# A change to a kernel

A Trainium2 kernel in raw Bass. Each change is traced through the code before it is run; then its result is given, and at the end why.

## The inputs

From the reference program:

~~~python
kernel_name = 'mk_xattn_ffn_d1_seqx_r2_a4c3f5'
~~~

The reference program's inputs, by name, type and shape:

~~~text
x: float32 [16, 256, 512]
ctx_768: float32 [16, 256, 384]
L0_xattn_ln1_g: float32 [512]
L0_xattn_ln1_b: float32 [512]
L0_xattn_ln2_g: float32 [384]
L0_xattn_ln2_b: float32 [384]
L0_xattn_Wq: float32 [512, 512]
L0_xattn_bq: float32 [512]
L0_xattn_Wk: float32 [384, 512]
L0_xattn_bk: float32 [512]
L0_xattn_Wv: float32 [384, 512]
L0_xattn_bv: float32 [512]
L0_xattn_Wo: float32 [512, 512]
L0_xattn_bo: float32 [512]
L0_ffn_fast_b: float32 [16, 16]
L0_ffn_w_fc: float32 [2048, 512]
L0_ffn_w_proj: float32 [512, 2048]
L0_ffn_u: float32 [2048, 16]
L0_ffn_v: float32 [16, 512]
L0_ffn_gate: float32 []
~~~

## The kernel

This version passes the check below. Parts that the changes do not touch are left out, as marked.

~~~python
from contextlib import ExitStack
import concourse.bass as bass
from concourse import mybir
P = 128
ALU = mybir.AluOpType
ACT = mybir.ActivationFunctionType
F32 = mybir.dt.float32
F32R = mybir.dt.float32r
BF16 = mybir.dt.bfloat16
FP16 = mybir.dt.float16
AX_X = mybir.AxisListType.X
HI, LO = 0, 1
STEP = 2.0 ** -24
EPS = 1e-5
TILES = 4
TOK = TILES * P
# ... lines 17 to 24 left out
BODY = [("L", 0)] + ATTENTION[8:]
# ... lines 26 to 34 left out
def on_act(unit):
    return unit[0] != "a"
def n_full(b, unit):
    return count(b, unit)
def n_act(b, unit):
    return count(b, unit, on_act)
def n_dve(b, unit):
    return count(b, unit)
def bank_of(b, unit):
    n = unit_list(b).index(unit)
    if b >= 0:
        return f"G{n % 2}"
    if n >= 8:
        return ("G0", "H0", "G1", "H1")[n % 4]
    return f"G{(n if n < 4 else n + 1) % 2}"
def bank_before(b, unit):
    seq, bank = unit_list(b), bank_of(b, unit)
    for u in reversed(seq[:seq.index(unit)]):
        if bank_of(b, u) == bank:
            return b, u
    if b < 0:
        return None
    for u in reversed(unit_list(b - 1)):
        if bank_of(b - 1, u) == bank:
            return b - 1, u
BODY_ORDER = {
# ... lines 61 to 67 stand in the diff
        "hi:3 n2:1 n2:2 s:1 hi:4 s:2 pT:0 up:5 n2:3 s:3 up:6 hi:5 pT:1 up:7 hi:6 w:0 w:1 w:2 up:8 hi:7 nx0+ up:9 hi:8 "
        "nx1+ hi:9 nx2+ xmove:8 xmove:13 up:10 xmove:10 xmove:12 xmove:14 xmove:9 up:11 xmove:15 hi:10 xmove:11 nx3+ "
        "hi:11 up:12 nc0+ xhi0 up:13 xhi1 xhi2 hi:12 hi:13 up:14 up:15 hi:14 xhi3 nc1+ hi:15 nc2+ nc3+ "
    ).split(),
    "dve": (
        "n1raw0 L:0 n1raw1 n1raw2 n1lo0 out01 sq:0 n1raw3 n1lo1 out23 lo:0 n1lo2 n1lo3 outsum01 sq:1 sq:2 n2raw0 t:0 "
        "outsum23 n2raw1 lo:1 n2lo0 n2lo1 lo:2 sq:3 n2raw2 t:1 t:2 n2lo2 s:0 s:1 sq:4 lo:3 s:2 n2:0 n2:1 sq:5 lo:4 "
        "n2:2 pT:0 s:3 sq:6 n2:3 pT:1 lo:5 xs01+ xs23+ w:0 w:1 lo:6 sq:7 w:2 a:0 a:1 lo:7 nX0 cs01+ sq:8 nX1 a:2 sq:9 "
        "a:3 nX2 nX3 lo:8 sq:10 cs23+ lo:9 sq:11 lo:10 xraw0 xraw1 lo:11 sq:12 xraw2 sq:13 xlo0 lo:12 lo:13 xlo1 xlo2 "
        "sq:14 sq:15 xraw3 lo:14 xlo3 lo:15 "
    ).split(),
    "pool": (
        "residual xs23+ a:0 a:1 a:2 a:3 cs23+ x32:0 x32:1 x32:2 x32:3 "
    ).split(),
}
FIRST_ORDER = {
    "pe": (
        "up:3 down:0 up:4 down:1 up:5 down:2 t:0 t:1 t:2 up:6 down:3 up:7 s:0 s:1 up:8 s:2 down:4 pT:0 s:3 up:9 pT:1 "
        "down:5 w:0 w:1 w:2 down:6 a:0 a:1 a:2 a:3 up:10 down:7 down:8 up:11 up:12 down:9 down:10 up:13 up:14 down:11 "
        "down:12 up:15 down:13 "
    ).split(),
    "act": (
        "up:2 n1hi0 hi:2 n1hi1 up:3 n1hi2 up:4 hi:3 n1hi3 t:0 t:1 up:5 n2hi0 n2hi1 n2hi2 t:2 hi:4 n2:0 up:6 hi:5 n2:1 "
        "n2:2 s:0 s:1 n2:3 s:2 up:7 pT:0 s:3 hi:6 pT:1 up:8 w:0 w:1 w:2 hi:7 hi:8 up:9 up:10 nx0+ nx1+ hi:9 nx2+ "
        "xmove:13 xmove:8 up:11 hi:10 nx3+ xmove:15 xmove:9 xmove:14 up:12 hi:11 xmove:11 xmove:10 xmove:12 hi:12 "
        "up:13 nc0+ nc1+ xhi0 hi:13 up:14 xhi1 hi:14 xhi2 xhi3 up:15 nc2+ hi:15 nc3+ "
    ).split(),
    "dve": (
        "n1raw0 sq:2 n1raw1 n1lo0 n1raw2 n1raw3 lo:2 sq:3 sq:4 n1lo1 n1lo2 n1lo3 t:0 lo:3 n2raw0 t:1 sq:5 n2raw1 "
        "n2lo0 n2raw2 t:2 n2lo1 lo:4 n2lo2 s:0 n2:0 lo:5 n2:1 s:1 n2:2 xs01+ s:2 sq:6 n2:3 pT:0 s:3 sq:7 lo:6 pT:1 "
        "sq:8 w:0 xs23+ w:1 w:2 cs01+ a:0 a:1 lo:7 lo:8 a:2 nX0 nX1 a:3 sq:9 sq:10 nX2 nX3 lo:9 lo:10 sq:11 cs23+ "
        "lo:11 sq:12 lo:12 sq:13 xraw0 xraw1 xlo0 xraw2 lo:13 sq:14 xraw3 lo:14 xlo1 xlo2 xlo3 sq:15 lo:15 "
    ).split(),
    "pool": (
        "residual xs23+ a:0 a:1 a:2 a:3 cs23+ x32:0 x32:1 x32:2 x32:3 "
    ).split(),
# ... lines 104 to 119 stand in the diff
def step(word):
    kind, _, n = word.partition(":")
    return (kind, int(n)) if n else kind
def body_words(b):
    return FIRST_ORDER if b == 0 else LAST_ORDER if b == GROUPS - 1 else BODY_ORDER
def body_steps(b, engine):
    return [step(word) for word in body_words(b)[engine] if not (word[-1] == "+" and b == GROUPS - 2)]
def moved_by_act(b, kind):
# ... lines 128 to 135 stand in the diff
        "wqT:0 wqT:1 vecs wqT:2 wqT:3 bq:0 wkT:0 wkT:1 wkT:2 M:0 M:1 turn:0 turn:1 wvT:0 turn:2 turn:3 n1T:0 wvT:1 "
# ... lines 137 to 144 stand in the diff
        "wvT:1 abs:8 store:2 M:2 n1T:0 abs:9 n1T:1 nx2 store:3 store:4 abs:10 wvT:2 store:5 wvo:0 nx3 abs:12 n1T:2 "
        "nc0 abs:13 wvo:1 n1T:3 nc1 abs:14 store:6 abs:16 wvo:2 store:7 store:8 n2T:0 n2T:1 nc2 abs:17 abs:18 nc3 "
        "store:9 store:10 n2T:2 M:3 n2T:3 store:11 abs:20 store:12 abs:21 abs:22 store:13 uhi t:0 fb:0 store:14 t:1 "
        "abs:24 abs:25 store:15 t:2 store:16 n2:0 store:17 abs:26 n2:1 n2:2 n2:3 s:0 s:1 store:18 s:2 pT:0 store:19 "
        "store:20 store:21 s:3 pT:1 ut:0 ut:1 abs:28 abs:29 store:22 abs:30 w:0 w:1 w:2 ut:2 nx0+ ut:3 store:23 nx1+ "
        "store:24 nx2+ diag nx3+ store:25 x:0 store:26 store:27 store:28 x:1 x:2 x:3 B.L:0 store:29 B.up:0 nc0+ nc1+ "
        "nc2+ B.hi:0 B.up:1 sprow_out store:30 B.hi:1 store:31 nc3+ "
    ).split(),
    "dve": (
        "wqT:1 bqacc abs:3 bq:0 wkT:0 wkT:1 invert:0 wkT:2 xs01 xs23 abs:7 round:0 round:1 M:0 round:2 round:3 "
        "invert:1 M:1 round:4 round:5 round:6 coacc M:2 round:7 cs01 n1T:0 n1T:1 cs23 abs:11 abs:15 invert:2 round:8 "
        "wvo:0 round:9 n1T:2 round:10 n1T:3 round:11 wvo:1 invert:3 round:12 wvo:2 n2T:0 round:13 n2T:1 co:0 round:14 "
        "round:15 residual:0 abs:19 n2T:2 M:3 n2T:3 invert:4 residual:1 round:16 uprep round:17 round:18 round:19 "
# ... lines 158 to 164 stand in the diff
    ).split(),
}
def prologue_steps(engine):
    steps = []
    for word in PROLOGUE[engine]:
        b = 0 if word.startswith("B.") else -1
        kind, _, n = word.removeprefix("B.").partition(":")
        if kind in JOB_KINDS:
            steps.append((b, ("job", JOBS.index((kind, int(n))))))
        else:
            steps.append((b, step(word.removeprefix("B."))))
    return steps
JOB_KINDS = ("wqT", "wkT", "M", "bq", "wvT", "wvo", "co", "fb")
JOBS = [(word.partition(":")[0], int(word.partition(":")[2])) for word in PROLOGUE["pe"]
        if word.partition(":")[0] in JOB_KINDS]
def mk_xattn_ffn(nc, x, ctx_768, ln1_g, ln1_b, ln2_g, ln2_b, Wq, bq, Wk, bk, Wv, bv, Wo, bo,
                 fast_b, w_fc, w_proj, u, v, gate, out):
    NB, S, D = x.shape
    DC = ctx_768.shape[2]
    E = Wq.shape[1]
    HID = w_fc.shape[0]
    RK = fast_b.shape[0]
    KD, KC, KE = D // P, DC // P, E // P
    NG = NB * S // TOK
    assert S == 256 and D == 512 and E == 512 and HID == NFF * P and RK == 16 and NG == GROUPS
    SM = float(E) ** -0.5
# ... lines 191 to 193 left out
    with ExitStack() as stack:
        def sb(name, shape, dt=F32, where=stack):
            return where.enter_context(nc.sbuf_tensor(name, shape, dt))
        def sem(name):
            return stack.enter_context(nc.semaphore(name))
# ... lines 199 to 214 left out
        xst = sb("xst", [P, TILES, 6])
        xmv = sb("xmv", [P, TILES, 2])
        xrs = sb("xrs", [P, TILES])
        xnm = sb("xnm", [P, TILES])
        cst = sb("cst", [P, TILES, 6])
        cmv = sb("cmv", [P, TILES, 2])
        crs = sb("crs", [P, TILES])
        cnm = sb("cnm", [P, TILES])
        mhalf = sb("mhalf", [P, TILES])
        spare = sb("spare", [P, 1])
        nst = sb("nst", [P, TILES, 6])
        nmv = sb("nmv", [P, TILES, 2])
        nrs = sb("nrs", [P, TILES])
        rowmax = sb("rowmax", [P, TILES])
        nmax = sb("nmax", [P, TILES])
        rowsum = sb("rowsum", [P, TILES])
        rinv = sb("rinv", [P, TILES])
        LINE = 2048
        sb("up_to_a_line", [P, (-nc.sbuf_base % LINE) // 4])
        fcT = sb("fcT", [P, KD, HID], F32R)
# ... lines 235 to 241 left out
        uT = sb("uT", [P, HID], F32R)
        FB = sb("FB", [P, KD, P], F32R)
        tstack = sb("tstack", [P, TOK], F32R)
        sprow = sb("sprow", [P, D])
        crow = sb("crow", [P, D])
        ctxb = sb("ctxb", [P, TILES, DC])
        xb = sb("xb", [P, TILES, D])
        with ExitStack() as below_both:
            x_rows = sb("x_rows", [P, TILES, D], F32, below_both)
        pbuf = sb("pbuf", [P, TILES, S])
        nrm = sb("nrm", [P, 2, D])
        x2a = sb("x2a", [P, TILES, D])
        bqrow = crow[:, :]
        absj = sprow[:, :].bitcast(BF16).rearrange("p (a d) -> p a d", a=2)
# ... lines 256 to 280 left out
        hi16_of = [None, under("odd_hi16", [P, KD, TOK], FP16)]
        odd = sb("odd_group", [P, 2, KD, TOK], F32R)
        x_blocks = under("x_blocks", [P, 4, TILES, KD, 32])
        n2T_raw = under("n2T_halves", [P, 2, KC, TOK])
        n2T = sb("n2T", [P, 2, KC, TOK], F32R)
        n1_blocks = under("n1_blocks", [P, 4, TILES, KD, 32])
        tT = sb("tT", [P, 2, KC, TOK], F32R)
        n2_blocks = under("n2_blocks", [P, 4, TILES, KC, 32])
        n1_rows = under("n1_rows", [P, TILES, D])
        pT = sb("pT", [P, 2, 2, 2, S], F32R)
        raw_of[0] = under("even_halves", [P, 2, KD, TOK])
        hi16_of[0] = under("even_hi16", [P, KD, TOK], FP16)
        even = sb("even_group", [P, 2, KD, TOK], F32R)
        group_of = [even, odd]
        rbuf = sb("rbuf", [P, 2, TOK])
        qbuf = sb("qbuf", [P, 2, 2, TOK], F32R)
        x2b = sb("x2b", [P, TILES, D])
        x2 = [x2a, x2b]
        Wo_s = x2a
        banks = {n: stack.enter_context(nc.psum_tensor(n, [P, 512], F32))
# ... lines 301 to 312 left out
        ring_in = [sem(f"ring{i}_in") for i in range(8)]
# ... lines 314 to 328 left out
        ut_stored = sem("ut_stored")
# ... lines 330 to 332 left out
        unit_act = sem("unit_act")
        unit_dve = sem("unit_dve")
# ... lines 335 to 345 left out
        xhi32_made = sem("xnT_hi_made_for_the_low_rank_passes")
        MOVES = 16 * 16
        res_made = sem("residual_made")
        up_full = sem("up_full")
# ... lines 350 to 357 left out
        HALVES = (slice(0, D // 2), slice(D // 2, D))
# ... lines 359 to 376 left out
        fc16 = fcT[:, :, :].bitcast(BF16).rearrange("p k (n h) -> p k n h", h=2)[:, :, :, 1]
        def xhi32(g, k):
            return group_of[(g + 1) % 2 if k < 2 else g % 2][:, HI, 2 + k % 2, :]
# ... lines 380 to 384 left out
        def piece_place(j):
            if j < NFF:
                return fcT[:, :, j * P:(j + 1) * P]
# ... lines 388 to 397 left out
        def piece_bank(j):
            return banks[f"O{j % 4}"][:, :].rearrange("p (k n) -> p k n", k=4)
        @block.sync
        def _(sp):
# ... lines 402 to 426 left out
            def early_load(kind, n):
                if kind == "Wq":
                    sp.dma_start(Wq_s[:, n, :], Wq[n * P:(n + 1) * P, :]).then_inc(wq_in[n], 16)
                elif kind == "Wk":
                    sp.dma_start(Wk_s[:, n, :], Wk[n * P:(n + 1) * P, :]).then_inc(wk_in[n], 16)
                elif kind == "x":
                    sp.dma_start(xb[:, :, :].rearrange("p (c t) d -> p c (t d)", c=2), x_in[0]).then_inc(x_in_s, 16)
                elif kind == "ctx":
                    sp.dma_start(ctxb[:, :, :].rearrange("p (c t) d -> p c (t d)", c=2), ctx_in[0]
                                 ).then_inc(ctx_in_s, 16)
                elif kind == "ring":
# ... lines 438 to 440 left out
                elif kind == "bqrow":
                    sp.wait_ge(rows_cleared, 1)
                    sp.dma_start(bqrow[0:1, :], bq.rearrange("(a d) -> a d", a=1)).then_inc(bq_in, 16)
                elif kind == "Wv":
                    sp.dma_start(Wv_s[:, :, :], Wv.rearrange("(c p) e -> p c e", p=P)).then_inc(wv_in, 16)
                elif kind == "bo":
                    sp.wait_ge(rows_cleared, 2)
                    sp.dma_start(borow[0:1, :], bo.rearrange("(a d) -> a d", a=1)).then_inc(bo_in, 16)
                elif kind == "lowrank":
# ... lines 450 to 485 left out
            for n, cols in enumerate(HALVES):
                sp.wait_ge(last_added, n + 1)
                sp.dma_start(out_v[NG - 1, 1][:, D + cols.start:D + cols.stop], x2[1][:, 3, cols]).then_inc(stored, 16)
            sp.wait_ge(stored, 32 * (NG - 1) + 16 * (TILES + 1))
        @block.gpsimd
        def _(pool):
            nc.gpsimd.memset(ident[:, :], 0.0).then_inc(pool_own, 1)
            pool.wait_ge(pool_own, 1)
            nc.gpsimd.affine_select(out=ident[:, :], in_=ident[:, :], compare_op=ALU.not_equal, fill=1.0, base=0,
                                    pattern=[[-1, P]], channel_multiplier=1).then_inc(ident_made, 1)
            nc.gpsimd.memset(ones[:, :], 1.0).then_inc(ones_made, 1)
            nc.gpsimd.memset(mhalf[:, :], -0.5).then_inc(pool_own, 1)
            pool.wait_ge(ident_made, 1)
            nc.gpsimd.tensor_copy(identh[:, :], ident[:, :]).then_inc(identh_made, 1)
            for row in (bqrow, borow):
                nc.gpsimd.memset(row, 0.0).then_inc(rows_cleared, 1)
            pool.wait_ge(pool_own, 2)
            done = {"n": 2}
            def plink(ins):
                done["n"] += 1
                ins.then_inc(pool_own, 1)
                pool.wait_ge(pool_own, done["n"])
            def steps(b, todo, odd=None):
                g = b + 1
                par = 0 if b < 0 else (odd + 1) % 2 if odd is not None else (b + 1) % 2
                for st in todo:
                    roots = {"xs23": (0, xrs[:, :], xnm[:, :]), "cs23": (1, crs[:, :], cnm[:, :]),
                             "xs23+": (2, xrs[:, :], xnm[:, :]), "cs23+": (3, crs[:, :], cnm[:, :])}
                    if st in roots:
                        n, var, minus = roots[st]
                        pool.wait_ge(in_var_made, 2 * g + n + 1)
                        plink(nc.gpsimd.tensor_tensor(var, var, mhalf[:, :], ALU.pow))
                        nc.gpsimd.tensor_tensor(minus, minus, var, ALU.mult).then_inc(in_rstd_made, 1)
# ... lines 519 to 529 stand in the diff
                        nc.gpsimd.tensor_tensor(nrs[:, t:t + 1], nrs[:, t:t + 1], mhalf[:, 0:1], ALU.pow
                                                ).then_inc(rstd_made, 1)
                    elif st == "tb":
                        pool.wait_ge(job_dve, job_count(JOBS.index(("bq", 0)), "dve"))
                        for m in range(KC):
                            pool.wait_ge(wk_in[m], 16)
                            nc.gpsimd.tensor_tensor(x2a[:, m, :], Wk_s[:, m, :], x2a[:, KC, :], ALU.mult
                                                    ).then_inc(tb_products, 1)
                    elif st[0] == "scale":
                        j = st[1]
                        for engine, done_by in (("act", abs_done), ("dve", abs_by_dve)):
                            if sums_by(engine, 4 * j + 4):
                                pool.wait_ge(done_by, sums_by(engine, 4 * j + 4))
                        if j < 4:
                            sc = scf[:, 4 * j:4 * j + 4]
                            nc.gpsimd.tensor_scalar(sc, asum[:, j, :], 1.0 / D, EPS, ALU.mult, ALU.max
                                                    ).then_inc(scales_made, 1)
                        else:
                            sc = spc[:, j - 4:j - 3]
                            plink(nc.gpsimd.tensor_tensor(psum4[:, 0:2], asum[:, j, 0:2], asum[:, j, 2:4], ALU.add))
                            plink(nc.gpsimd.tensor_tensor(psum4[:, 2:3], psum4[:, 0:1], psum4[:, 1:2], ALU.add))
                            nc.gpsimd.tensor_scalar(sc, psum4[:, 2:3], 1.0 / HID, EPS, ALU.mult, ALU.max
                                                    ).then_inc(scales_made, 1)
                    elif st == "residual" or st[0] == "residual":
                        pool.wait_ge(x_in_s, 16 * (g + 1))
                        if b < 0:
# ... lines 556 to 563 left out
                        for t in range(TILES) if st == "residual" else st[1:]:
# ... lines 565 to 571 left out
        def _(act):
# ... lines 573 to 577 left out
            def job(n):
# ... lines 579 to 581 left out
                bank = banks[f"H{n % 2}"]
# ... lines 583 to 589 left out
                elif kind == "M":
                    act.wait_ge(vcols_made, 1)
                    nc.scalar.activation(M[:, HI, c, :], bank[:, 0:DC], ACT.Copy, scale=g1c[:, c:c + 1]
                                         ).then_inc(job_act, 1)
                elif kind == "wvo":
                    act.wait_ge(vcols_made, 1)
                    nc.scalar.activation(Wvo[:, HI, c, :], bank[:, :], ACT.Copy, scale=g2c[:, c:c + 1]
                                         ).then_inc(job_act, 1)
                elif kind == "fb":
                    nc.scalar.activation(FBp[:, :, :, HI, :], fb_of(bank), ACT.Copy).then_inc(job_act, 1)
            def unit(b, un):
# ... lines 601 to 603 left out
                bank = banks[bank_of(b, un)]
                wide = bank[:, :].rearrange("p (k n) -> p k n", k=4)
                cols = slice(t * P, (t + 1) * P)
                if kind == "s":
                    if un == ("s", 0) and not (b <= 0):
                        act.wait_ge(y_added, 4 * b)
                    act.wait_ge(unit_dve, n_dve(b, un))
                    nc.scalar.activation(pbuf[:, t, :], bank[:, 0:S], ACT.Exp, bias=nmax[:, t:t + 1], scale=SM,
                                         accum_out=rowsum[:, t:t + 1]).then_inc(unit_act, 1)
                    return
                act.wait_ge(unit_full, n_full(b, un))
                if kind == "x":
                    nc.scalar.activation(hi16_of[0][:, :, cols], wide, ACT.Copy).then_inc(unit_act, 1)
                elif kind == "L":
                    nc.scalar.activation(tstack[:, :], bank[:, :], ACT.Copy).then_inc(unit_act, 1)
                elif kind == "n1T":
                    if b < 0 and t == 0:
                        job_read(act, JOBS.index(("wkT", KC - 1)))
                    nc.scalar.activation(group_of[0][:, HI, :, cols], wide, ACT.Copy).then_inc(unit_act, 1)
                elif kind == "n2T":
                    if b < 0 and t == 0:
                        act.wait_ge(tb_products, KC)
                    nc.scalar.activation(n2T[:, HI, :, cols], wide[:, 0:KC, :], ACT.Copy).then_inc(unit_act, 1)
                elif kind == "t":
                    if b < 0 and t == 0:
                        act.wait_ge(tb_made, KC)
                    nc.scalar.activation(tT[:, HI, t, :], bank[:, :], ACT.Identity, bias=tbias[:, t:t + 1]
                                         ).then_inc(unit_act, 1)
                elif kind == "w":
                    nc.scalar.activation(tT[:, HI, t, :], bank[:, :], ACT.Copy).then_inc(unit_act, 1)
                elif kind == "pT":
                    nc.scalar.activation(pT[:, HI, t, :, :], bank[:, :].rearrange("p (j q) -> p j q", j=2),
                                         ACT.Copy).then_inc(unit_act, 1)
            def steps(b, todo, odd=None):
                for st in todo:
                    kind, j = st if isinstance(st, tuple) else (st, None)
                    if kind in ("x", "L", "n1T", "n2T", "t", "s", "w", "pT", "a"):
                        unit(b, st)
                    elif kind == "up":
                        act.wait_ge(up_full, NFF * b + j + 1)
# ... lines 644 to 647 left out
                        nc.scalar.activation(rbuf[:, j % 2, :], banks[f"H{j % 2}"][:, :], ACT.Relu,
                                             scale=scf[:, j:j + 1]).then_inc(relu_made, 1)
                    elif kind == "hi":
# ... lines 651 to 655 left out
                        nc.scalar.activation(squares(b, j)[:, HI, :], rbuf[:, j % 2, :], ACT.Copy
# ... lines 657 to 667 left out
                    elif kind[:4] == "n1hi":
                        k = int(kind[4])
                        raw, halves = raw_of[(b + 1) % 2], group_of[(b + 1) % 2]
                        act.wait_ge(n1raw_made, KD * b + k + 1)
                        nc.scalar.activation(halves[:, HI, k, :], raw[:, LO, k, :], ACT.Copy).then_inc(n1hi_made, 1)
                    elif kind[:4] == "n2hi":
                        k = int(kind[4])
                        act.wait_ge(n2raw_made, KC * b + k + 1)
                        nc.scalar.activation(n2T[:, HI, k, :], n2T_raw[:, LO, k, :], ACT.Copy).then_inc(n2Thi_made, 1)
                    elif kind[:3] == "xhi":
                        k = int(kind[3])
                        act.wait_ge(xraw_made, KD * b + k + 1)
                        nc.scalar.activation(hi16_of[(b + 1) % 2][:, k, :], raw_of[(b + 1) % 2][:, LO, k, :], ACT.Copy
# ... lines 681 to 691 left out
                    elif kind == "n2":
# ... lines 693 to 695 left out
                        nc.scalar.activation(group_of[(b + 1) % 2][:, HI, j, 0:DC], ctxb[:, j, :], ACT.Copy
# ... lines 697 to 715 left out
                    elif kind == "vecs":
                        act.wait_ge(vrows_turned, 1)
                        nc.scalar.activation(vcols[:, :], banks["G1"][:, 0:NV], ACT.Copy).then_inc(vcols_made, 1)
                    elif kind == "g2":
                        act.wait_ge(g2_full, 1)
                        nc.scalar.activation(g2row, banks["G0"][:, 0:DC], ACT.Copy).then_inc(g2_made, 1)
                    elif kind == "uhi":
                        act.wait_ge(u_scaled, 1)
                        nc.scalar.activation(unat4[:, :, :, HI, :].bitcast(F32R), u4, ACT.Copy).then_inc(uhi_made, 1)
# ... lines 725 to 730 left out
                    elif kind == "sprow_out":
                        act.wait_ge(sprow_full, 1)
                        nc.scalar.activation(sprow[:, :], banks["O0"][:, :], ACT.Copy).then_inc(sprow_made, 1)
# ... lines 734 to 736 left out
                    elif kind == "ut":
                        act.wait_ge(ut_full, j + 1)
                        nc.scalar.activation(uT[:, j * 512:(j + 1) * 512], banks[f"O{(j + 23) % 4}"][:, :], ACT.Copy
                                             ).then_inc(ut_stored, 1)
            run_bodies(steps, "act")
        @block.vector
        def _(dve):
# ... lines 744 to 751 left out
            def job(n):
# ... lines 753 to 755 left out
                bank = banks[f"H{n % 2}"]
# ... lines 757 to 768 left out
                elif kind == "M":
                    dve.wait_ge(job_act, job_count(n, "act"))
                    nc.vector.scalar_tensor_tensor(out=M[:, LO, c, :], in0=bank[:, 0:DC], scalar=g1c[:, c:c + 1],
                                                   in1=M[:, HI, c, :], op0=ALU.mult, op1=ALU.subtract
                                                   ).then_inc(job_dve, 1)
                elif kind == "wvo":
                    dve.wait_ge(job_act, job_count(n, "act"))
                    nc.vector.scalar_tensor_tensor(out=Wvo[:, LO, c, :], in0=bank[:, :], scalar=g2c[:, c:c + 1],
                                                   in1=Wvo[:, HI, c, :], op0=ALU.mult, op1=ALU.subtract)
# ... lines 778 to 785 left out
                elif kind == "fb":
                    dve.wait_ge(job_act, job_count(n, "act"))
                    nc.vector.tensor_tensor(FBp[:, :, :, LO, :], fb_of(bank), FBp[:, :, :, HI, :], ALU.subtract
                                            ).then_inc(job_dve, 1)
            def unit(b, un):
                kind, t = un
                bank = banks[bank_of(b, un)]
                wide = bank[:, :].rearrange("p (k n) -> p k n", k=4)
                cols = slice(t * P, (t + 1) * P)
                if kind == "s":
                    dve.wait_ge(unit_full, n_full(b, un))
                    link(nc.vector.tensor_reduce(rowmax[:, t:t + 1], bank[:, 0:S], AX_X, ALU.max))
                    nc.vector.tensor_scalar(nmax[:, t:t + 1], rowmax[:, t:t + 1], -SM, None, ALU.mult
                                            ).then_inc(unit_dve, 1)
                    return
                if kind == "a":
# ... lines 802 to 804 left out
                    nc.vector.scalar_tensor_tensor(out=here[:, t, :], in0=bank[:, :], scalar=rinv[:, t:t + 1],
                                                   in1=here[:, t, :], op0=ALU.mult, op1=ALU.add
                                                   ).then_inc(unit_dve, 1)
                    dve.wait_ge(unit_dve, n_dve(b, un))
# ... lines 809 to 812 left out
                dve.wait_ge(unit_act, n_act(b, un))
                if kind == "x":
                    nc.vector.tensor_tensor(group_of[0][:, LO, :, cols], wide, hi16_of[0][:, :, cols], ALU.subtract
                                            ).then_inc(unit_dve, 1)
                elif kind == "L":
                    nc.vector.tensor_tensor(tstack[64:128, :], bank[64:128, :], tstack[64:128, :], ALU.subtract
                                            ).then_inc(unit_dve, 1)
                elif kind == "n1T":
                    nc.vector.tensor_tensor(group_of[0][:, LO, :, cols], wide, group_of[0][:, HI, :, cols], ALU.subtract
                                            ).then_inc(unit_dve, 1)
                elif kind == "n2T":
                    nc.vector.tensor_tensor(n2T[:, LO, :, cols], wide[:, 0:KC, :], n2T[:, HI, :, cols], ALU.subtract
                                            ).then_inc(unit_dve, 1)
                elif kind == "t":
                    nc.vector.scalar_tensor_tensor(out=tT[:, LO, t, :], in0=bank[:, :], scalar=tbias[:, t:t + 1],
                                                   in1=tT[:, HI, t, :], op0=ALU.add, op1=ALU.subtract
                                                   ).then_inc(unit_dve, 1)
                elif kind == "w":
                    nc.vector.tensor_tensor(tT[:, LO, t, :], bank[:, :], tT[:, HI, t, :], ALU.subtract
                                            ).then_inc(unit_dve, 1)
                elif kind == "pT":
                    nc.vector.tensor_tensor(pT[:, LO, t, :, :], bank[:, :].rearrange("p (j q) -> p j q", j=2),
                                            pT[:, HI, t, :, :], ALU.subtract).then_inc(unit_dve, 1)
                    link(nc.vector.reciprocal(rinv[:, 2 * t:2 * t + 2], rowsum[:, 2 * t:2 * t + 2]))
            cur = {"par": 0}
            def evacuate(g, t, cols=slice(0, D)):
# ... lines 839 to 844 left out
                nc.vector.tensor_tensor(ybuf[t][:, cols], banks[f"O{t}"][:, cols], sprow[:, cols], ALU.mult
                                        ).then_inc(y_made, 1)
            def steps(b, todo, odd=None):
# ... lines 848 to 850 left out
                for st in todo:
                    kind, j = st if isinstance(st, tuple) else (st, None)
                    if kind in ("x", "L", "n1T", "n2T", "t", "s", "w", "pT", "a"):
                        unit(b, st)
                    elif kind == "n2":
                        dve.wait_ge(n2hi_made, 4 * (b + 1) + j + 1)
                        rows = group_of[(b + 1) % 2]
                        nc.vector.tensor_tensor(rows[:, LO, j, 0:DC], ctxb[:, j, :], rows[:, HI, j, 0:DC],
                                                ALU.subtract).then_inc(n2lo_made, 1)
                    elif kind[:5] == "n1raw":
                        k = int(kind[5])
                        dve.wait_ge(n1_moved, MOVES * (b + 1))
                        nc.vector.transpose(raw_of[(b + 1) % 2][:, LO, k, :],
                                            n1_blocks[:, :, :, k, :].rearrange("p i t n -> p t i n")
                                            ).then_inc(n1raw_made, 1)
                    elif kind[:4] == "n1lo":
                        k = int(kind[4])
                        raw, halves = raw_of[(b + 1) % 2], group_of[(b + 1) % 2]
                        dve.wait_ge(n1hi_made, KD * b + k + 1)
                        nc.vector.tensor_tensor(halves[:, LO, k, :], raw[:, LO, k, :], halves[:, HI, k, :],
                                                ALU.subtract).then_inc(n1lo_made, 1)
                    elif kind[:5] == "n2raw":
                        k = int(kind[5])
                        dve.wait_ge(n2_moved, MOVES * (b + 1))
                        nc.vector.transpose(n2T_raw[:, LO, k, :],
                                            n2_blocks[:, :, :, k, :].rearrange("p i t n -> p t i n")
                                            ).then_inc(n2raw_made, 1)
                    elif kind[:4] == "n2lo":
                        k = int(kind[4])
                        dve.wait_ge(n2Thi_made, KC * b + k + 1)
                        nc.vector.tensor_tensor(n2T[:, LO, k, :], n2T_raw[:, LO, k, :], n2T[:, HI, k, :],
                                                ALU.subtract).then_inc(n2Tlo_made, 1)
                    elif kind[:4] == "xraw":
                        k = int(kind[4])
                        dve.wait_ge(x_moved, MOVES * (b + 1))
                        nc.vector.transpose(raw_of[(b + 1) % 2][:, LO, k, :],
                                            x_blocks[:, :, :, k, :].rearrange("p i t n -> p t i n")
                                            ).then_inc(xraw_made, 1)
                    elif kind[:3] == "xlo":
                        k = int(kind[3])
                        raw, halves = raw_of[(b + 1) % 2], group_of[(b + 1) % 2]
                        dve.wait_ge(xhi_made, KD * b + k + 1)
                        nc.vector.tensor_tensor(halves[:, LO, k, :], raw[:, LO, k, :], hi16_of[(b + 1) % 2][:, k, :],
# ... lines 894 to 896 left out
                    elif kind == "bqacc":
# ... lines 898 to 901 left out
                        link(nc.vector.scalar_tensor_tensor(out=acc, in0=Wq_s[:, 0, :], scalar=b1c[:, 0:1], in1=bqrow,
# ... lines 903 to 921 left out
                    elif kind[:2] in ("xs", "cs"):
# ... lines 923 to 929 left out
                        if part == "23":
                            link_to_aggr(last)
                            for t in range(TILES):
# ... lines 933 to 938 left out
                    elif kind[:2] == "nX":
                        t = int(kind[2])
                        dve.wait_ge(rstd_made, TILES * g + 1 + t)
# ... lines 942 to 946 left out
                    elif kind in ("out01", "out23"):
                        for t in (0, 1) if kind == "out01" else (2, 3):
                            evacuate(b - 1, t)
                    elif kind in ("outsum01", "outsum23"):
                        for t in (0, 1) if kind == "outsum01" else (2, 3):
# ... lines 952 to 954 left out
                    elif kind == "sq":
# ... lines 956 to 958 left out
                    elif kind == "lo":
                        dve.wait_ge(sqhi_made, NFF * b + j + 1)
                        nc.vector.tensor_tensor(squares(b, j)[:, LO, :], rbuf[:, j % 2, :], squares(b, j)[:, HI, :],
# ... lines 962 to 966 left out
                    elif kind == "round":
                        gr, i = j // 4, j % 4
                        row = slice(i, i + 1) if gr < 4 else slice(0, 1)
# ... lines 970 to 991 left out
                    elif kind == "ulo":
                        dve.wait_ge(uhi_made, 1)
                        nc.vector.tensor_tensor(unat4[:, :, :, LO, :], u4, unat4[:, :, :, HI, :], ALU.subtract
                                                ).then_inc(unat_made, 1)
            run_bodies(steps, "dve")
            for t in range(TILES - 1):
                evacuate(NG - 1, t)
            for n, cols in enumerate(HALVES):
                evacuate(NG - 1, TILES - 1, cols)
                dve.wait_ge(y_made, 4 * NG + n)
                nc.vector.tensor_tensor(x2[1][:, 3, cols], x2[1][:, 3, cols], ybuf[3][:, cols], ALU.add
                                        ).then_inc(last_added, 1)
        @block.tensor
        def _(pe):
            pe.wait_ge(ident_made, 1)
            def job(n):
                kind, c = JOBS[n]
                bank = banks[f"H{n % 2}"]
# ... lines 1010 to 1052 left out
                    mm = pe.matmul(bank, w, m, start=(first and i == 0), stop=(last and i == len(pairs) - 1))
                return mm
            THREE = [(HI, HI), (HI, LO), (LO, HI)]
            def unit(b, un):
                kind, t = un
                name = bank_of(b, un)
                bank = banks[name]
                before = bank_before(b, un)
                cols = slice(t * P, (t + 1) * P)
                if b < 0 and name[0] == "H" and before is None:
                    job_read(pe, max(n for n in range(len(JOBS)) if f"H{n % 2}" == name))
                elif before:
                    if before[1][0] == "s":
                        pe.wait_ge(unit_act, n_act(*before))
                    else:
                        pe.wait_ge(unit_dve, n_dve(*before))
                if b < 0 and un == ("n1T", 1):
                    pe.wait_ge(vcols_made, 1)
                if b < 0 and un == ("n1T", 0):
                    pe.wait_ge(g2_made, 1)
                if kind in ("x", "n1T", "n2T"):
                    src, made = {"x": (nrm[:, t % 2, :], xn_made), "n1T": (nrm[:, t % 2, :], n1_made),
                                 "n2T": (ctxb[:, t, :], n2_made)}[kind]
                    pe.wait_ge(made, 4 * (b + 1) + t + 1)
                    for k in range(KC if kind == "n2T" else KD):
                        mm = pe.transpose(bank[:, k * P:(k + 1) * P], src[:, k * P:(k + 1) * P], ident[:, :])
# ... lines 1079 to 1085 stand in the diff
                        pe.wait_ge(unit_dve, n_dve(-1, ("x", 3)))
                        mm = products(bank[:, :], [(FB[:, k, :], xnT[:, LO, k, :]) for k in range(KD)], first=False)
                    else:
                        products(bank[:, :], highs, last=False)
                        pe.wait_ge(xlo_made, KD * b)
                        mm = products(bank[:, :], [(FB[:, k, :], xnT[:, LO, k, :]) for k in range(KD)], first=False)
                elif kind == "t":
                    if b < 0 and t == 0:
                        job_read(pe, JOBS.index(("M", KD - 1)))
                    n1T = group_of[(b + 1) % 2]
                    if b < 0:
                        pe.wait_ge(unit_dve, n_dve(b, ("n1T", 3)))
                    else:
                        pe.wait_ge(n1lo_made, KD * (b + 1))
                    mm = products(bank[:, :], [(M[:, w, k, cols], n1T[:, m, k, :]) for k in range(KD) for w, m in THREE])
                elif kind == "s":
                    c = t // 2
                    if t == 0:
                        pe.wait_ge(unit_dve, n_dve(b, ("t", 2)))
                    if t == 0 and b >= 0:
                        pe.wait_ge(n2Tlo_made, KC * (b + 1))
                    mm = products(bank[:, 0:S], [(tT[:, w, k, cols], n2T[:, m, k, c * S:(c + 1) * S])
                                                 for k in range(KC) for w, m in THREE])
                elif kind == "w":
                    n2rows = group_of[(b + 1) % 2]
                    if t == 0:
                        pe.wait_ge(n2lo_made, 4 * (b + 2))
                    if t == 0 and b < 0:
                        pe.wait_ge(unit_dve, n_dve(b, ("pT", 0)))
                        products(bank[:, 0:S], [(n2rows[:, w, j, cols], pT[:, m, 0, j, :])
                                                for j in range(2) for w, m in THREE])
                        pe.wait_ge(unit_act, n_act(b, ("pT", 1)))
                        products(bank[:, S:2 * S], [(n2rows[:, w, 2 + j, cols], pT[:, HI, 1, j, :])
                                                    for j in range(2) for w in (HI, LO)], last=False)
                        pe.wait_ge(unit_dve, n_dve(b, ("pT", 1)))
                        mm = products(bank[:, S:2 * S], [(n2rows[:, HI, 2 + j, cols], pT[:, LO, 1, j, :])
                                                         for j in range(2)], first=False)
                    else:
                        if t == 0:
                            pe.wait_ge(unit_dve, n_dve(b, ("pT", 1)))
                        for c in range(2):
                            mm = products(bank[:, c * S:(c + 1) * S],
                                          [(n2rows[:, w, 2 * c + j, cols], pT[:, m, c, j, :])
                                           for j in range(2) for w, m in THREE])
                elif kind == "pT":
                    pe.wait_ge(unit_act, n_act(b, ("s", 2 * t + 1)))
# ... lines 1132 to 1135 left out
                elif kind == "a":
                    if t == 0 and b < 0:
                        job_read(pe, JOBS.index(("wvo", KC - 1)))
                        pe.wait_ge(unit_act, n_act(b, ("w", 2)))
                        products(bank[:, :], [(tT[:, HI, k, cols], Wvo[:, m, k, :]) for k in range(KC)
                                              for m in (HI, LO)], last=False)
                        pe.wait_ge(unit_dve, n_dve(b, ("w", 2)))
                        mm = products(bank[:, :], [(tT[:, LO, k, cols], Wvo[:, HI, k, :]) for k in range(KC)],
                                      first=False)
                    else:
                        if t == 0:
                            pe.wait_ge(unit_dve, n_dve(b, ("w", 2)))
                        mm = products(bank[:, :], [(tT[:, w, k, cols], Wvo[:, m, k, :]) for k in range(KC)
                                                   for w, m in THREE])
                mm.then_inc(unit_full, 1)
            def turn_free(j):
                if j >= 4:
                    piece_stored(pe, j - 4)
            def down(b, j):
                pe.wait_ge(sqlo_made, NFF * b + j + 1)
                if j == 0:
                    if b == 0:
                        for k in range(4):
                            piece_stored(pe, PIECES - 4 + k)
                        pe.wait_ge(sprow_made, 1)
                    else:
                        pe.wait_ge(y_made, 4 * b)
                for t in range(TILES):
                    for h in (HI, LO):
# ... lines 1165 to 1198 stand in the diff
                            pe.wait_ge(identh_made, 1)
                        turn_free(j)
                        if j >= 23:
                            pe.wait_ge(ut_stored, min(j - 22, 4))
                        for k in range(4):
                            cols = slice(k * P, (k + 1) * P)
                            mm = pe.matmul(banks[f"O{j % 4}"][:, cols], rounded[:, j % 8, cols], identh[:, :],
                                           start=True, stop=True)
                        mm.then_inc(tern_turned, 1)
                    elif kind == "vecs":
                        pe.wait_ge(vrows_in, 16 * 5)
                        pe.transpose(banks["G1"][:, 0:NV], vrows[:, :], ident[0:NV, 0:NV]).then_inc(vrows_turned, 1)
                        for k in range(KC):
                            row = 2 * KD + k
                            mm = pe.matmul(banks["G0"][:, k * P:(k + 1) * P], ident[0:NV, row:row + 1].broadcast_to([NV, P]),
                                           vrows[:, :], start=True, stop=True)
                        mm.then_inc(g2_full, 1)
                    elif kind == "ut":
                        if j == 0:
                            pe.wait_ge(unat_made, 1)
                        turn_free(j + 23)
                        for i in range(4):
                            mm = pe.transpose(banks[f"O{(j + 23) % 4}"][:, i * P:(i + 1) * P],
                                              unat[:, 4 * j + i, :, :].rearrange("p i r -> p (i r)"), ident[:, :])
                        mm.then_inc(ut_full, 1)
                    elif kind == "sprow":
                        pe.wait_ge(diag_made, 1)
                        piece_stored(pe, PIECES - 4)
                        for t in range(KD):
                            mm = pe.matmul(banks["O0"][:, t * P:(t + 1) * P], ones[:, :], bvrep[:, t, :],
# ... lines 1229 to 1231 left out
            for t in range(TILES):
                for j in range(NFF - 4, NFF):
                    pe.wait_ge(sqlo_made, NFF * (NG - 1) + j + 1)
                    for h in (HI, LO):
                        mm = pe.matmul(banks[f"O{t}"][:, :], squares(NG - 1, j)[:, h, t * P:(t + 1) * P], projT[:, j, :],
                                       start=False, stop=(j == NFF - 1 and h == LO))
# ... lines 1238 to 1260 left out
~~~

## The check

Each version is built for the chip and then run in the instruction-level simulator with its race detector on. The run must end, and the outputs must be finite and agree with the reference within bounds. A version can fail by a data race, a semaphore race, a deadlock, NaN or inf, wrong values, a read of memory that it has not written, or a refusal by the build. The simulator fills memory that was never written with NaN and refuses most reads of bytes that still belong to an earlier tile. The race detector takes semaphore waits and drains, with what follows from them, as order. Queue order serves between TensorE's matmuls and transposes, except in the row-tile case below; on another engine it does not order a compute instruction's write after an earlier compute instruction's read, whatever the distance. It also counts as data races, when nothing orders them, two engines on one PSUM bank and 32-partition quadrant, reads included; two matmuls from different row tiles of one tiling mode into one bank and quadrant; and two Pool instructions in which different Q7 cores both read or both write the same 16 partitions, the cores being counted from each operand's start partition. A wait on an engine's compute instruction covers its earlier compute instructions. Most reads of SBUF or PSUM bytes last written under another tensor's name are refused, padding included.

## Change 1, to the kernel above

~~~diff
--- before.py
+++ after.py
@@ -61,7 +61,7 @@
     "pe": (
         "down-:14 L:0 up:0 down-:15 up:1 up:2 up:3 down:0 t:0 t:1 t:2 down:1 up:4 down:2 s:0 s:1 up:5 s:2 pT:0 up:6 "
         "s:3 down:3 down:4 pT:1 up:7 w:0 w:1 down:5 w:2 up:8 a:0 a:1 up:9 a:2 down:6 a:3 down:7 up:10 up:11 down:8 "
-        "up:12 down:9 up:13 down:10 up:14 down:11 up:15 down:12 down:13 "
+        "down:9 up:12 up:13 down:10 down:11 up:14 up:15 down:12 down:13 "
     ).split(),
     "act": (
         "L:0 n1hi0 n1hi1 n1hi2 up:0 hi:0 up:1 n1hi3 up:2 t:0 hi:1 n2hi0 n2hi1 hi:2 up:3 t:1 n2:0 t:2 n2hi2 s:0 up:4 "
@@ -104,16 +104,16 @@
 }
 LAST_ORDER = {
     "pe": (
-        "down-:14 L:0 down-:15 up:0 up:1 up:2 down:0 up:3 down:1 up:4 down:2 up:5 down:3 up:6 down:4 up:7 down:5 up:8 "
-        "down:6 up:9 down:7 up:10 down:8 up:11 down:9 up:12 down:10 up:13 up:14 up:15 down:11 "
+        "down-:14 L:0 down-:15 up:0 up:1 up:2 up:3 down:0 down:1 up:4 up:5 down:2 down:3 up:6 up:7 down:4 down:5 up:8 "
+        "up:9 down:6 down:7 up:10 up:11 down:8 down:9 up:12 up:13 down:10 up:14 up:15 down:11 "
     ).split(),
     "act": (
-        "L:0 up:0 hi:0 up:1 hi:1 up:2 hi:2 up:3 hi:3 up:4 hi:4 up:5 hi:5 up:6 hi:6 up:7 hi:7 up:8 hi:8 up:9 hi:9 "
-        "up:10 hi:10 up:11 hi:11 up:12 hi:12 up:13 hi:13 up:14 hi:14 up:15 hi:15 "
+        "L:0 up:0 hi:0 up:1 hi:1 up:2 hi:2 up:3 hi:3 up:4 up:5 hi:4 hi:5 up:6 up:7 hi:6 hi:7 up:8 up:9 hi:8 hi:9 "
+        "up:10 up:11 hi:10 hi:11 up:12 up:13 hi:12 hi:13 up:14 hi:14 up:15 hi:15 "
     ).split(),
     "dve": (
-        "L:0 out01 out23 sq:0 lo:0 outsum01 sq:1 lo:1 outsum23 sq:2 lo:2 sq:3 lo:3 sq:4 lo:4 sq:5 lo:5 sq:6 lo:6 sq:7 "
-        "lo:7 sq:8 lo:8 sq:9 lo:9 sq:10 lo:10 sq:11 lo:11 sq:12 lo:12 sq:13 lo:13 sq:14 lo:14 sq:15 lo:15 "
+        "L:0 out01 out23 sq:0 lo:0 outsum01 sq:1 lo:1 outsum23 sq:2 lo:2 sq:3 lo:3 sq:4 sq:5 lo:4 lo:5 sq:6 sq:7 lo:6 "
+        "lo:7 sq:8 sq:9 lo:8 lo:9 sq:10 sq:11 lo:10 lo:11 sq:12 sq:13 lo:12 lo:13 sq:14 lo:14 sq:15 lo:15 "
     ).split(),
     "pool": [],
 }
@@ -128,8 +128,8 @@
     return [int(word[len(kind) + 1:]) for word in body_words(b)["act"] if word.startswith(kind + ":")]
 PROLOGUE = {
     "sp": (
-        "Wq:0 Wq:1 ring:0 Wq:2 bqrow ring:1 bo Wq:3 ring:2 Wk:2 ring:3 Wk:0 Wk:1 lowrank x:0 ring:4 ring:5 ring:6 "
-        "ring:7 Wv:0 ring:8 ring:9 ctx:0 ring:10 ring:11 ring:12 ring:13 ring:14 ring:15 ring:16 ring:17 ring:18 "
+        "Wq:0 Wq:1 ring:0 Wq:2 bqrow ring:1 bo Wq:3 ring:2 Wk:2 ring:3 Wk:0 Wk:1 x:0 ring:4 ring:5 ring:6 "
+        "ring:7 Wv:0 ring:8 ring:9 ctx:0 ring:10 ring:11 ring:12 ring:13 ring:14 ring:15 lowrank ring:16 ring:17 ring:18 "
         "ring:19 ring:20 ring:21 ring:22 ring:23 ring:24 ring:25 ring:26 ring:27 ring:28 ring:29 ring:30 ring:31 next "
     ).split(),
     "pe": (
@@ -137,8 +137,8 @@
         "M:2 turn:4 wvT:2 turn:5 turn:6 n1T:1 wvo:0 n1T:2 wvo:1 n1T:3 wvo:2 turn:7 turn:8 n2T:0 turn:9 turn:10 n2T:1 "
         "turn:11 turn:12 co:0 n2T:2 M:3 n2T:3 fb:0 turn:13 turn:14 turn:15 t:0 t:1 t:2 turn:16 turn:17 turn:18 "
         "turn:19 turn:20 s:0 s:1 s:2 turn:21 pT:0 s:3 ut:0 ut:1 ut:2 turn:22 pT:1 w:0 w:1 w:2 turn:23 turn:24 ut:3 "
-        "a:0 a:1 a:2 a:3 turn:25 x:0 turn:26 turn:27 turn:28 x:1 x:2 turn:29 turn:30 x:3 sprow B.L:0 B.up:0 B.up:1 "
-        "B.up:2 turn:31 "
+        "a:0 a:1 a:2 a:3 turn:25 x:0 turn:26 turn:27 turn:28 x:1 x:2 turn:29 turn:30 x:3 sprow B.main:0 B.L:0 B.main:1 "
+        "B.rank:0 turn:31 B.rank:1 B.up:2 "
     ).split(),
     "act": (
         "wqT:0 vecs wqT:2 abs:0 abs:1 wqT:3 g2 abs:2 tb Wo abs:4 abs:5 M:0 abs:6 M:1 nx0 wvT:0 store:0 store:1 nx1 "
@@ -158,7 +158,7 @@
         "abs:23 residual:2 t:0 ulo invert:5 round:20 residual:3 round:21 fb:0 t:1 t:2 round:22 n2:0 round:23 abs:27 "
         "s:0 s:1 n2:1 invert:6 s:2 round:24 n2:2 round:25 pT:0 s:3 abs:31 n2:3 round:26 round:27 pT:1 B.xs01 B.xs23 "
         "w:0 w:1 invert:7 w:2 round:28 B.cs01 round:29 a:0 a:1 nX0 a:2 a:3 nX1 nX2 round:30 nX3 x:0 x:1 x:2 x:3 "
-        "B.cs23 B.L:0 B.sq:0 round:31 B.lo:0 B.sq:1 B.lo:1 "
+        "B.cs23 round:31 B.L:0 B.sq:0 B.lo:0 B.sq:1 B.lo:1 "
     ).split(),
     "pool": (
         "scale:0 tb xs23 scale:1 scale:2 cs23 scale:3 scale:4 scale:5 scale:6 scale:7 B.xs23 a:0 a:1 a:2 a:3 x32:0 x32:1 x32:2 x32:3 B.cs23 "
@@ -519,11 +519,15 @@
                     elif st[0] == "x32":
                         k = st[1]
                         if b < 0:
-                            pool.wait_ge(unit_act, n_act(b, ("x", 3)))
+                            cols = slice(k * P, (k + 1) * P)
+                            pool.wait_ge(unit_act, n_act(b, ("x", k)))
                             pool.wait_ge(rounded_made, 28)
+                            for n in (0, 1):
+                                nc.gpsimd.tensor_copy(group_of[(g + 1 + n) % 2][:, HI, 2:4, cols],
+                                                      hi16_of[0][:, 2 * n:2 * n + 2, cols]).then_inc(xhi32_made, 1)
                         else:
                             pool.wait_ge(xhi_made, KD * b + k + 1)
-                        nc.gpsimd.tensor_copy(xhi32(g, k), hi16_of[g % 2][:, k, :]).then_inc(xhi32_made, 1)
+                            nc.gpsimd.tensor_copy(xhi32(g, k), hi16_of[g % 2][:, k, :]).then_inc(xhi32_made, 1)
                     elif st[0] == "a":
                         t = st[1]
                         pool.wait_ge(var_made, TILES * g + t + 1)
@@ -1079,7 +1083,7 @@
                 elif kind == "L":
                     xnT = group_of[b % 2]
                     highs = [(FB[:, k, :], xhi32(b, k)) for k in range(KD)]
-                    pe.wait_ge(xhi32_made, KD * (b + 1))
+                    pe.wait_ge(xhi32_made, 2 * TILES + KD * b)
                     if b == 0:
                         job_read(pe, JOBS.index(("fb", 0)))
                         products(bank[:, :], highs, last=False)
@@ -1165,34 +1169,61 @@
                         mm = pe.matmul(banks[f"O{t}"][:, :], qbuf[:, j % 2, h, t * P:(t + 1) * P], projT[:, j, :],
                                        start=(j == 0 and h == HI), stop=(j == NFF - 1 and h == LO))
                 mm.then_inc(down_full, 1)
+            latest = {"pass": None, "half": LO}
+            def order_of_halves():
+                return (latest["half"], 1 - latest["half"])
+            def done(full):
+                latest["pass"].then_inc(full, 1)
+            def up_half(b, j, h, start, stop):
+                if b == 0 and j == 0:
+                    if h == HI:
+                        pe.wait_ge(unit_act, n_act(-1, ("x", 3)))
+                    else:
+                        pe.wait_ge(unit_dve, n_dve(-1, ("x", 3)))
+                for k in range(KD):
+                    ternary = (fc16 if h == HI else fcT)[:, k, j * P:(j + 1) * P]
+                    tokens = hi16_of[b % 2][:, k, :] if h == HI else group_of[b % 2][:, LO, k, :]
+                    latest["pass"] = pe.matmul(banks[f"H{j % 2}"][:, :], ternary, tokens,
+                                               start=(start and k == 0), stop=(stop and k == KD - 1))
+                latest["half"] = h
+            def low_rank(b, j, stop):
+                if j == 0:
+                    pe.wait_ge(unit_dve, n_dve(b, ("L", 0)))
+                    if b == 0:
+                        pe.wait_ge(ut_stored, 4)
+                latest["pass"] = pe.matmul(banks[f"H{j % 2}"][:, :], uT[:, j * P:(j + 1) * P], tstack[:, :],
+                                           start=False, stop=stop)
+                latest["half"] = LO
             def steps(b, todo, odd=None):
                 for st in todo:
                     kind, j = st if isinstance(st, tuple) else (st, None)
                     if kind in ("x", "L", "n1T", "n2T", "t", "s", "w", "pT", "a"):
                         unit(b, st)
+                        latest["half"] = LO
                     elif kind == "job":
                         job(j)
-                    elif kind == "up":
+                    elif kind in ("up", "main"):
                         if b > 0 or j >= 2:
                             pe.wait_ge(relu_made, NFF * b + j - 1)
-                        xnT = group_of[b % 2]
                         if b == 0:
                             piece_stored(pe, j)
-                        for k in range(KD):
-                            pe.matmul(banks[f"H{j % 2}"][:, :], fc16[:, k, j * P:(j + 1) * P], hi16_of[b % 2][:, k, :],
-                                      start=(k == 0), stop=False)
-                            pe.matmul(banks[f"H{j % 2}"][:, :], fcT[:, k, j * P:(j + 1) * P], xnT[:, LO, k, :],
-                                      start=False, stop=False)
-                        if j == 0:
-                            pe.wait_ge(unit_dve, n_dve(b, ("L", 0)))
-                            if b == 0:
-                                pe.wait_ge(ut_stored, 4)
-                        pe.matmul(banks[f"H{j % 2}"][:, :], uT[:, j * P:(j + 1) * P], tstack[:, :],
-                                  start=False, stop=True).then_inc(up_full, 1)
+                        halves = order_of_halves() if kind == "up" and j > 0 else (HI, LO)
+                        for h in halves:
+                            up_half(b, j, h, start=(h == halves[0]),
+                                    stop=(h == HI and h == halves[1]))
+                            if h == LO and kind == "up":
+                                low_rank(b, j, stop=(h == halves[1]))
+                        if kind == "up":
+                            done(up_full)
+                    elif kind == "rank":
+                        low_rank(b, j, stop=True)
+                        done(up_full)
                     elif kind == "down":
                         down(b, j)
+                        latest["half"] = LO
                     elif kind == "down-":
                         down(b - 1, j)
+                        latest["half"] = LO
                     elif kind == "turn":
                         pe.wait_ge(rounded_made, j + 1)
                         if j == 0:
~~~

### Trace

1. Hunks in order.
 - Body PE order: down:9 moves before up:12, and down:11 before up:14 (banks H0/H1, O0-O3, qbuf).
 - Last-group PE, ACT and DVE orders are paired (same banks, rbuf, squares).
 - SP prologue: `lowrank` moves after ring:15.
 - PE prologue: `B.main:0 B.L:0 B.main:1 B.rank:0 turn:31 B.rank:1 B.up:2` (H0, H1, the L bank, O3).
 - DVE prologue: round:31 moves before B.L:0.
 - Pool x32, b < 0: two copies per token tile, xhi32_made +2 each.
 - PE L: waits for `2 * TILES + KD * b`.
 - PE up: split into HI half, LO half and low-rank pass with alternating order; new kinds main and rank.

2. Body order. down:9 waits sqlo for j = 9. DVE runs "lo:8 sq:10 cs23+ lo:9"; sq:10 needs up:10, which PE issues before down:8. ACT has hi:9 before up:10. down:11 needs lo:11, which stands before sq:12 on DVE; ACT has "hi:11 up:12". No printed cycle arises.

3. Last group. PE runs up:2 up:3 down:0 down:1 up:4 up:5 down:2. up:3 needs relu count 2 beyond the base, so ACT up:1. ACT hi:2 may need down:0, which needs lo:0. ACT up:4 up:5 reuse rbuf slots 0 and 1, freed by lo:2 and lo:3; DVE runs lo:3 before sq:4 sq:5. Then hi:4 needs sq:4, and lo:4 needs hi:4. Middle trip: up:9 needs relu of up:7, which precedes hi:6 on ACT. End: up:14 hi:14 up:15 hi:15 against sq:14 lo:14 sq:15 lo:15; down:11 needs lo:11, earlier. Closed, as far as the printed order shows.

4. `lowrank` moved. Does ring:15 need something that needs lowrank? Eight ring slots mean ring:15 follows the use of ring:7, and DVE runs round:7 before uprep. uprep stands after round:16. fb and ulo come later still. The body of the lowrank load is left out, so its own waits are not judged; no cycle shows.

5. Pool x32. With g = 0, n = 0 writes group_of[1][HI, 2:4] from hi16 blocks 0:2 and n = 1 writes group_of[0][HI, 2:4] from blocks 2:4. `xhi32(0, k)` gives group_of[1] for k < 2 and group_of[0] otherwise, at 2 + k % 2: the same places. For k = 0 the wait is now ACT x:0 rather than x:3. Are old readers of group_of[0] done? These include the w matmuls on n2rows; PE x:0 follows w:2 and ACT x:0 waits on that unit_full, so those are. The odd buffer keeps its wait `rounded_made, 28`; its earlier occupants are in left-out lines. Count: 4 tiles x 2 = 8 = 2 * 4 + 4 * 0; at b = 1 it is 12 = 8 + 4. The SBUF-to-SBUF copy is legal on Pool.

6. Accumulation flags. main:0: HI k = 0 start, no stop; LO neither; rank:0 stop. up:2 after rank:1: latest half is LO, so the order is LO (start at k = 0), rank without stop, HI with stop on k = 3. up:3 in the group: if latest is HI, then HI starts, LO follows, rank stops. The L unit between main:0 and rank:0 writes a G bank, not H0, so H0's open group is not cleared. The Trainium skill's PSUM page makes a zero region one bank by quadrants, so main:1's start on H1 leaves H0 alone. latest["pass"] is the last matmul issued when done() increments up_full. Closed.

7. Banks at the handover: who last read H0 before main:0? unit_list(-1) must follow the issue order, since its counts are semaphore values. It holds n1T 4, n2T 4, t 3, s 4, pT 2, w 3, a 4, x 4, which gives 28. So x:0 to x:3 are n = 24 to 27, and `("G0", "H0", "G1", "H1")[n % 4]` puts x:0 in G0, x:1 in H0, x:2 in G1, x:3 in H1. ACT reads H0 for x:1, then DVE reads it: `nc.vector.tensor_tensor(group_of[0][:, LO, :, cols], wide, hi16_of[0]...)` with `.then_inc(unit_dve, 1)`.

8. What does main:0 wait for? b = 0 and j = 0 skip relu_made. `piece_stored(pe, 0)` concerns an early piece. Then h = HI: `pe.wait_ge(unit_act, n_act(-1, ("x", 3)))`, and the four matmuls write all of H0. The wait on unit_dve for x:3 comes only at h = LO, after those four. In the old order B.L:0 came first and waited `unit_dve, n_dve(-1, ("x", 3))` before up:0 touched H0. That cover is gone for the HI half.

9. Is DVE's x:1 ordered by another path?
 - PE x:3 waits for xn_made 4, from nX3, which precedes x:0 on DVE.
 - x:3's bank_before is n = 23, a:3, also before.
 - turn:30 waits for round:30, before nX3.
 - sprow waits for diag_made, and diag is an ACT word before x:0; its piece 28 is stored by ACT before ACT x:1.
 - ACT x:3 waits for unit_full of x:3 in its printed lines, and DVE reads follow ACT through unit_act, not the reverse.

 Lines 601-603 of ACT's unit are left out and are not guessed at. On the printed lines nothing orders the DVE read of H0 before the HI matmuls.

10. Does H1 suffer too? B.L:0 and main:0's LO half wait for unit_dve x:3 before main:1, so H1 is covered. The L bank waits for x:0 through bank_before. Only H0 is exposed.

11. Order round turn:31: rounded_made 32 comes from DVE round:31, now before DVE L:0. Its rounded slot 7 needs turn:23, long past. ACT up:0 needs rank:0, ahead of turn:31; ACT up:1 needs rank:1. store:31 stands after hi:1 and feeds nothing that rank:1 waits on. B.up:2 waits relu count 1. No cycle.

12. Weighing. DVE's x:1 read of H0 against main:0's HI matmuls has no printed edge. DVE still has x:1, x:2 and x:3 to do when ACT's x:3 releases PE, so actual overlap depends on timing, but the detector needs only the missing order. The Trainium skill's PSUM page makes a matmul write against a VectorE read of one bank and quadrant a collision; even without overlap in time it is a write after an unordered read. Flags, counts and slot orders close. The forecast is a data race on PSUM bank H0 at the first main pass.

Verdict before the run: it fails with a data race (chance of passing: 19 in 100).

### Result

The version failed with a data race.

~~~text
PsumBankConflict: PSUM bank conflict (core 0): PE WRITE(H0) and the earlier DVE READ(H0) both use PSUM bank 2, partitions 0-31, and nothing orders them: the earlier instruction is DVE instruction #171 and engine PE is only synchronized with DVE instructions through #169.
Prior Instruction I-2909 : DVE TensorTensor wait:S[unit_act]>=22 out=[dt.float32r@even_group_set+2176:[[4096, 128], [512, 4], [1, 128]]] in=[dt.float32@H0_set:[[512, 128], [1, 512]], dt.float16@even_hi16_set+128:[[2048, 128], [512, 4], [1, 128]]] op=AluOpType.subtract  update:S[unit_dve]++1
Current Instruction I-5281 :  PE Matmult wait:S[unit_act]>=24 out=[dt.float32@H0_set:[[512, 128], [1, 512]]] in=[dt.float16@even_hi16_set:[[2048, 128], [1, 512]], dt.bfloat16@fcT_set+1:[[16384, 128], [2, 128]]] start_tensor_calc=True stop_tensor_calc=False tile_size=(128, 128) tile_position=(0, 0) 
~~~

## Trying a fix

Step 9 found it: I-5281 is `main:0`'s HI matmul into H0, waiting only for `unit_act` 24 (ACT `x:3`). I-2909, DVE #171, is `x:1`'s subtract after `unit_act` 22, reading H0; PE is ordered only through #169. `main:0` needs DVE's `x:1` count.

~~~diff
--- before.py
+++ after.py
@@ -1179,4 +1179,5 @@
                     if h == HI:
                         pe.wait_ge(unit_act, n_act(-1, ("x", 3)))
+                        pe.wait_ge(unit_dve, n_dve(-1, ("x", 1)))
                     else:
                         pe.wait_ge(unit_dve, n_dve(-1, ("x", 3)))
~~~

The wait covers DVE's read of H0 by `x:1` before the first HI matmul. `x:0` is covered for G0 by `bank_before`, and `x:3` for H1 by the LO wait. DVE's `x:1` needs only `x:1` on PE and ACT, both earlier, so no cycle arises. The count is one that DVE reaches in order. What stays open is a second fault in the reordered groups, whose `hi` and `sq` waits are left out. Chance of passing: 82 in 100.

The patched version passed the check.

The pass confirms the cure: the wait for DVE's `x:1` orders the read of H0 before the first write. It takes no more order than that; HI can still run beside DVE's `x:2` and `x:3`. "needs only `x:1` on PE and ACT" is too narrow: DVE's `x:1` also follows `round:30`, `nX3` and `x:0` in DVE's own list, all free of `main:0`. The patched version was not run on a chip.

## Why change 1 failed

A PE write to a PSUM bank and quadrant needs order after every engine's read of that bank and quadrant, DVE's as well as ACT's; the message and the Trainium skill's PSUM page agree. Before the change, `B.L:0` preceded `up:0` and its wait for DVE's `x:3` covered H0. On a chip (not run) an overlap raises PSUM_COLLISION and can give wrong data, and a DVE that lags far enough reads overwritten values.

The trace in hindsight. The forecast was right. Steps 7 to 9 decided it, and they hold. Step 12 says too much in "DVE still has x:1, x:2 and x:3 to do when ACT's x:3 releases PE": the printed waits hold back only DVE's x:3 until then, and whether x:1 is done depends on timing.

Steps 2 to 4 rest in part on left-out lines for the hi, sq and lowrank waits, and step 9 leaves ACT's unit lines unseen; the message confirms that they order nothing here. The patched version keeps the new orders, the x32 copies, the flags and the 8-count, so its pass settles those doubts for the simulator.

To carry over. When a matmul pass is moved ahead of a unit whose wait used to cover it, name every other engine that last read or wrote the target PSUM bank in the quadrants that the pass writes, and check that each of those accesses is ordered before the pass, by a wait on it or by what follows from other waits. A wait on one reader does not by itself cover a second reader.
